# Set-up of the attention vectors: layer-two vector loaded by a broadcast DMA, layer-one vectors spread head by head, and the DVE projection order adjusted to match

A Trainium2 kernel in raw Bass, reviewed for correctness before it was run.

## The reference

~~~python
import numpy as np
import jax
import jax.numpy as jnp
def _softmax(x, axis=-1):
    return jax.nn.softmax(x, axis=axis)
def _gelu(x):
    return jax.nn.gelu(x, approximate=True)
def _silu(x):
    return jax.nn.silu(x)
def _sigmoid(x):
    return jax.nn.sigmoid(x)
def _layernorm(x, axis=-1, eps=1e-05):
    m = jnp.mean(x, axis=axis, keepdims=True)
    v = jnp.var(x, axis=axis, keepdims=True)
    return (x - m) / jnp.sqrt(v + eps)
def _scatter_add(tgt, idx, src, axis=0):
    return tgt.at[idx].add(src)
def _segment_sum(src, seg, n):
    return jax.ops.segment_sum(src, seg, n)
kernel_name = 'mk_adj_preln_d1_adj_r2_463647'
def setup_inputs(seed: int=0):
    np.random.seed(seed)
    _w = jnp.asarray
    def _rec_inputs():
        import jax
        import jax.numpy as jnp
        _gk = jax.random.key(seed)
        x = 7.22e-05 + 1 * jax.random.normal(jax.random.fold_in(_gk, 1), (64, 128, 256), jnp.float32)
        _w = (1.0 + jnp.arange(128, dtype=jnp.float32)) ** (-0.5)
        _w = _w / _w.mean()
        _pij = jnp.clip(0.03125 * _w[:, None] * _w[None, :], 0.0, 1.0)
        _a = jax.random.uniform(jax.random.fold_in(_gk, 2), (128, 128)) < _pij
        adj = _a.astype(jnp.int32)
        return (x, adj)
    x, adj = _rec_inputs()
    def _L0_gnn_setup():
        import jax, jax.numpy as jnp
        import numpy as np
        LEAKY_ALPHA = 0.01
        NEG_INF = -1000000000.0
        LN_EPS = 1e-05
        def _gat_heads(x, adj, W, a):
            O = W.shape[-1]
            Wh = jnp.einsum('bnf,hfo->bhno', x, W)
            f1 = jnp.einsum('bhno,ho->bhn', Wh, a[:, :O])
            f2 = jnp.einsum('bhno,ho->bhn', Wh, a[:, O:])
            e = f1[:, :, :, None] + f2[:, :, None, :]
            e = jnp.where(e > 0, e, LEAKY_ALPHA * e)
            e = jnp.where(adj[None, None] > 0, e, NEG_INF)
            attn = jax.nn.softmax(e, axis=-1)
            return jnp.einsum('bhnm,bhmo->bhno', attn, Wh)
        key = jax.random.key(seed)
        ks = jax.random.split(key, 10)
        B, N, F_in, F_hid, H, F_out, D_ff = (8, 1024, 256, 256, 4, 256, 256)
        s = 0.05
        return {'enc_inputs': jax.random.normal(ks[0], (B, N, F_in), jnp.float32), 'adj': jax.random.randint(ks[1], (N, N), 0, 2, jnp.int32), 'W_heads': jax.random.normal(ks[2], (H, F_in, F_hid), jnp.float32) * s, 'a_heads': jax.random.normal(ks[3], (H, 2 * F_hid), jnp.float32) * s, 'W_out': jax.random.normal(ks[4], (H * F_hid, F_out), jnp.float32) * s, 'a_out': jax.random.normal(ks[5], (2 * F_out,), jnp.float32) * s, 'w1': jax.random.normal(ks[6], (F_out, D_ff), jnp.float32) * s, 'b1': jnp.zeros((D_ff,), jnp.float32), 'w2': jax.random.normal(ks[7], (D_ff, F_out), jnp.float32) * s, 'b2': jnp.zeros((F_out,), jnp.float32), 'ln_gamma': jnp.ones((F_out,), jnp.float32), 'ln_beta': jnp.zeros((F_out,), jnp.float32)}
    _L0_gnn_all = _L0_gnn_setup()
    _L0_gnn_in = {k: v for k, v in _L0_gnn_all.items() if k in ('W_heads', 'a_heads', 'W_out', 'a_out', 'w1', 'b1', 'w2', 'b2', 'ln_gamma', 'ln_beta')}
    del _L0_gnn_all
    return {'x': x, 'adj': adj, 'L0_gnn_W_heads': _L0_gnn_in['W_heads'], 'L0_gnn_a_heads': _L0_gnn_in['a_heads'], 'L0_gnn_W_out': _L0_gnn_in['W_out'], 'L0_gnn_a_out': _L0_gnn_in['a_out'], 'L0_gnn_w1': _L0_gnn_in['w1'], 'L0_gnn_b1': _L0_gnn_in['b1'], 'L0_gnn_w2': _L0_gnn_in['w2'], 'L0_gnn_b2': _L0_gnn_in['b2'], 'L0_gnn_ln_gamma': _L0_gnn_in['ln_gamma'], 'L0_gnn_ln_beta': _L0_gnn_in['ln_beta']}
def reference(x, adj, L0_gnn_W_heads, L0_gnn_a_heads, L0_gnn_W_out, L0_gnn_a_out, L0_gnn_w1, L0_gnn_b1, L0_gnn_w2, L0_gnn_b2, L0_gnn_ln_gamma, L0_gnn_ln_beta):
    import jax
    import jax.numpy as jnp
    def _L0_gnn_ref(enc_inputs, adj, W_heads, a_heads, W_out, a_out, w1, b1, w2, b2, ln_gamma, ln_beta):
        import jax, jax.numpy as jnp
        import numpy as np
        LEAKY_ALPHA = 0.01
        NEG_INF = -1000000000.0
        LN_EPS = 1e-05
        def _gat_heads(x, adj, W, a):
            O = W.shape[-1]
            Wh = jnp.einsum('bnf,hfo->bhno', x, W)
            f1 = jnp.einsum('bhno,ho->bhn', Wh, a[:, :O])
            f2 = jnp.einsum('bhno,ho->bhn', Wh, a[:, O:])
            e = f1[:, :, :, None] + f2[:, :, None, :]
            e = jnp.where(e > 0, e, LEAKY_ALPHA * e)
            e = jnp.where(adj[None, None] > 0, e, NEG_INF)
            attn = jax.nn.softmax(e, axis=-1)
            return jnp.einsum('bhnm,bhmo->bhno', attn, Wh)
        B, N, _ = enc_inputs.shape
        h = jax.nn.elu(_gat_heads(enc_inputs, adj, W_heads, a_heads))
        h = jnp.transpose(h, (0, 2, 1, 3)).reshape(B, N, -1)
        out = _gat_heads(h, adj, W_out[None], a_out[None])[:, 0]
        out = jax.nn.elu(out)
        ffn = jnp.maximum(out @ w1 + b1, 0.0) @ w2 + b2
        y = ffn + out
        mu = jnp.mean(y, axis=-1, keepdims=True)
        var = jnp.var(y, axis=-1, keepdims=True)
        return (y - mu) / jnp.sqrt(var + LN_EPS) * ln_gamma + ln_beta
    h = jnp.maximum(_layernorm(x, axis=-1), 0.0)
    x = x + _L0_gnn_ref(h, adj, L0_gnn_W_heads, L0_gnn_a_heads, L0_gnn_W_out, L0_gnn_a_out, L0_gnn_w1, L0_gnn_b1, L0_gnn_w2, L0_gnn_b2, L0_gnn_ln_gamma, L0_gnn_ln_beta)
    return x
_drawn_inputs = setup_inputs
def setup_inputs(seed=0):
    import zlib
    import numpy as np
    out = dict(_drawn_inputs(seed))
    spreads = {'L0_gnn_b1': (0.0, 0.1),
     'L0_gnn_b2': (0.0, 0.1),
     'L0_gnn_ln_gamma': (1.0, 0.2),
     'L0_gnn_ln_beta': (0.0, 0.1)}
    factors = {}
    for name, (base, spread) in spreads.items():
        noise = np.random.default_rng([zlib.crc32(name.encode()), seed]).standard_normal(out[name].shape)
        drawn = base * np.exp(spread * noise) if base else spread * noise
        out[name] = jnp.asarray(drawn.astype(out[name].dtype))
    for name, factor in factors.items():
        out[name] = (out[name] * factor).astype(out[name].dtype)
    return out
~~~

## The kernel before

This version passed the check below.

Parts that the change does not touch are left out, as marked.

~~~python
from contextlib import ExitStack
import concourse.bass as bass
from concourse import mybir
F32 = mybir.dt.float32
F32R = mybir.dt.float32r
I32 = mybir.dt.int32
ALU = mybir.AluOpType
ACT = mybir.ActivationFunctionType
AX_X = mybir.AxisListType.X
BIG = float(2.0 ** 100)
ALPHA = 0.01
EPS = 1e-5
def gat_block(nc, x, adj, W_heads, a_heads, W_out, a_out, w1, b1, w2, b2, gamma, beta, out):
    B, N, F = x.shape
    H, _, O = W_heads.shape
    P = 128
    assert N == P and F == O == 2 * P and H == 4
    PAIRS = B // 2
    KC = F // P
    HC = H * O // P
    WC = H * O + 2 * H
    G = 3
    GW = WC // G
    F1, F2 = H * O, H * O + H
    WO = O + 2
    assert GW * G == WC and GW <= 512 and PAIRS % 2 == 0
    x_pairs = x.rearrange("(i b) n f -> i n b f", b=2)
    out_pairs = out.rearrange("(i b) n f -> i n b f", b=2)
    with ExitStack() as ctx:
        def sb(name, shape, dt=F32):
            return ctx.enter_context(nc.sbuf_tensor(name, [P] + shape, dt))
        def ps(name, banks):
            return ctx.enter_context(nc.psum_tensor(name, [P, banks, 512], F32))
        def sem(name):
            return ctx.enter_context(nc.semaphore(name))
        ident = sb("ident", [P])
        ident_r = sb("ident_r", [P], F32R)
        head_rows = sb("head_rows", [H, P], F32R)
        one_head_rows = sb("one_head_rows", [P], F32R)
        adj_sb = sb("adj_sb", [N], I32)
        mask = sb("mask", [N])
        wh_raw = sb("wh_raw", [KC, H * O])
        wh_hi = sb("wh_hi", [KC, WC], F32R)
        wh_lo = sb("wh_lo", [KC, WC], F32R)
        wo_raw = sb("wo_raw", [HC, O])
        wo_hi = sb("wo_hi", [HC, WO], F32R)
        wo_lo = sb("wo_lo", [HC, WO], F32R)
        w12_raw = sb("w12_raw", [2, KC, 256])
        w12_hi = sb("w12_hi", [2, KC, 256], F32R)
        w12_lo = sb("w12_lo", [2, KC, 256], F32R)
        a_row = sb("a_row", [H * 2 * O + 2 * O])
        ones = sb("ones", [P])
        wa = sb("wa", [KC, 2, H])
        woa = sb("woa", [HC, 2])
        b1_col = sb("b1_col", [KC])
        b2_b = sb("b2_b", [O])
        gamma_b = sb("gamma_b", [O])
        beta_b = sb("beta_b", [O])
        neg_half = sb("neg_half", [2])
        eps_row = sb("eps_row", [2])
        neg_one = sb("neg_one", [2])
        x_sb = sb("x_sb", [2, 2, F])
        stats1 = sb("stats1", [2, 6])
        mv1 = sb("mv1", [2, 2])
        veps1 = sb("veps1", [2])
        rstd1 = sb("rstd1", [2])
        nmean1 = sb("nmean1", [2])
        nbias1 = sb("nbias1", [2])
        hn = sb("hn", [2, F])
        hT_hi = sb("hT_hi", [KC, 2 * N], F32R)
        hT_lo = sb("hT_lo", [KC, 2 * N], F32R)
        wh = sb("wh", [2, 2, WC])
        f2_cols = sb("f2_cols", [2, P], F32R)
        f2_rows = sb("f2_rows", [2 * N], F32R)
        masked = sb("masked", [2, H, N])
        score = sb("score", [2, H, N])
        nmax_f2 = sb("nmax_f2", [2, H])
        nmax_s = sb("nmax_s", [2, H])
        nshift = sb("nshift", [2, H])
# ... lines 80 to 82 left out
        probT = sb("probT", [2, H, N])
        e1 = sb("e1", [2, HC * N])
        y1 = sb("y1", [2, HC * N])
        hc_hi = sb("hc_hi", [2, HC, N], F32R)
        hc_lo = sb("hc_lo", [2, HC, N], F32R)
        wh2 = sb("wh2", [2, WO])
        g_cols = sb("g_cols", [2, P], F32R)
# ... lines 90 to 100 left out
        o2 = sb("o2", [2, O])
        o2b = sb("o2b", [2, O])
        oT_hi = sb("oT_hi", [KC, 2 * N], F32R)
        oT_lo = sb("oT_lo", [KC, 2 * N], F32R)
        ff = sb("ff", [KC, 2 * N])
        ff_hi = sb("ff_hi", [KC, 2 * N], F32R)
        ff_lo = sb("ff_lo", [KC, 2 * N], F32R)
        y2 = sb("y2", [2, O])
        stats2 = sb("stats2", [2, 6])
        mv2 = sb("mv2", [2, 2])
        veps2 = sb("veps2", [2])
        rstd2 = sb("rstd2", [2])
        nmean2 = sb("nmean2", [2])
        nbias2 = sb("nbias2", [2])
        yn = sb("yn", [2, O])
        xr = sb("xr", [2, 2, F])
        xrb = sb("xrb", [2, F])
        yg = sb("yg", [2, O])
        out_sb = sb("out_sb", [2, F])
        wh_ps = ps("wh_ps", 2)
        at_ps = ps("at_ps", 2)
        sc_ps = ps("sc_ps", 2)
        mix_ps = ps("mix_ps", 1)
        ffn_ps = ps("ffn_ps", 1)
        at_v = at_ps[:, :, :].rearrange("p k c -> p (k c)")
        sc_v = sc_ps[:, :, :].rearrange("p k (h b m) -> p (k h) b m", h=2, b=2)
        sc_bank0, sc_bank1 = sc_ps[:, 0, :], sc_ps[:, 1, :]
        mix, ffn = mix_ps[:, 0, :], ffn_ps[:, 0, :]
        a_banks = [at_ps[:, 0, :], at_ps[:, 1, :], sc_bank0, sc_bank1, mix]
        scratch = [t[:, b, k * O:(k + 1) * O] for t in (e1, y1) for b in range(2) for k in range(HC * N // O)]
        hT_bank = wh_ps[:, 0, :]
        def halves(bank):
            return bank.rearrange("p (a c) -> p a c", a=2)
        adj_in = sem("adj_in")
        wh_in = sem("wh_in")
        wo_in = sem("wo_in")
        w12_in = sem("w12_in")
        rows_in = sem("rows_in")
        ident_zero = sem("ident_zero")
        ident_set = sem("ident_set")
        neg_set = sem("neg_set")
        cols_zero = sem("cols_zero")
        ident_r_set = sem("ident_r_set")
        head_rows_set = sem("head_rows_set")
        mask_set = sem("mask_set")
        a_in = sem("a_in")
        ones_set = sem("ones_set")
        a_spread = sem("a_spread")
        wa_set = sem("wa_set")
        wa_hi_set = sem("wa_hi_set")
        wa_lo_set = sem("wa_lo_set")
        wh_hi_set = sem("wh_hi_set")
        wh_lo_set = sem("wh_lo_set")
        woa_set = sem("woa_set")
        woa_hi_set = sem("woa_hi_set")
        woa_lo_set = sem("woa_lo_set")
        wo_hi_set = sem("wo_hi_set")
# ... lines 158 to 233 left out
        xr_in = [sem("xr_in_even"), sem("xr_in_odd")]
        xrb_set = sem("xrb_set")
        yg_set = sem("yg_set")
        out_set = sem("out_set")
        stored = sem("stored")
        def exists(p):
            return 0 <= p < PAIRS if isinstance(p, int) else True
        def later(p, first):
            return p >= first if isinstance(p, int) else True
        def count(per_pair, p, k):
            return p * per_pair + k
        def loaded(p, par):
            return (p - par) * 8 + 16
        FIRST, LAST = 4, PAIRS - 3
        UNROLL = 2
        LOOPED = (LAST + 1 - FIRST) // UNROLL * UNROLL
        def periods(eng, period):
            for i in range(FIRST):
                period(i, i % 2)
            with eng.Fori(0, LOOPED // UNROLL) as it:
                for i in range(FIRST, FIRST + UNROLL):
                    period(it * UNROLL + i, i % 2)
            for i in range(FIRST + LOOPED, PAIRS + 3):
                period(i, i % 2)
        block = ctx.enter_context(nc.Block())
        @block.sync
        def _(sp):
            sp.dma_start(x_sb[:, 0, :, :], x_pairs[0]).then_inc(x_in[0], 16)
            sp.dma_start(a_row[0:1, 0:H * 2 * O], a_heads.rearrange("(u h) c -> u (h c)", u=1)).then_inc(a_in, 16)
            sp.dma_start(a_row[0:1, H * 2 * O:], a_out.rearrange("(u c) -> u c", u=1)).then_inc(a_in, 16)
            for k in range(KC):
                sp.dma_start(wh_raw[:, k, :].rearrange("p (h o) -> p h o", h=H),
                             W_heads[:, k * P:(k + 1) * P, :].rearrange("h p o -> p h o")).then_inc(wh_in, 16)
            sp.dma_start(wo_raw[:, :, :], W_out.rearrange("(c p) o -> p c o", p=P)).then_inc(wo_in, 16)
            sp.dma_start(adj_sb[:, :], adj).then_inc(adj_in, 16)
            sp.dma_start(w12_raw[:, 0, :, :], w1.rearrange("(c p) o -> p c o", p=P)).then_inc(w12_in, 16)
            sp.dma_start(w12_raw[:, 1, :, :], w2.rearrange("(c p) o -> p c o", p=P)).then_inc(w12_in, 16)
            sp.dma_start(b1_col[:, :], b1.rearrange("(c p) -> p c", p=P), allow_slow_non_contiguous=True).then_inc(rows_in, 16)
            for row, src in ((b2_b, b2), (gamma_b, gamma), (beta_b, beta)):
                sp.dma_start(row[:, :], src.rearrange("(u c) -> u c", u=1).to_broadcast([P, O])).then_inc(rows_in, 16)
            def period(i, par):
                if exists(i + 1):
                    p = i + 1
                    if later(p, 2):
                        sp.wait_ge(hn_set, count(1, p - 2, 1))
                    sp.dma_start(x_sb[:, 1 - par, :, :], x_pairs[p]).then_inc(x_in[1 - par], 16)
                if exists(i - 2):
                    p = i - 2
                    if later(p, 2):
                        sp.wait_ge(xrb_set, count(1, p - 2, 1))
                    sp.dma_start(xr[:, par, :, :], x_pairs[p]).then_inc(xr_in[par], 16)
                if exists(i - 3):
                    p = i - 3
                    sp.wait_ge(out_set, count(1, p, 1))
                    sp.dma_start(out_pairs[p], out_sb[:, :, :]).then_inc(stored, 16)
            periods(sp, period)
            sp.wait_ge(stored, count(16, PAIRS, 0))
        @block.tensor
        def _(pe):
            def product(dst, w_hi, w_lo, m_hi, m_lo, hi_ready=None, lo_ready=None):
                n = len(w_hi)
                for c in range(n):
                    pe.matmul(dst, w_hi[c], m_hi[c], start=(c == 0), stop=False)
# ... lines 297 to 311 left out
            def project(p, b, g):
                if b == 0 and g == 0:
                    pe.wait_ge(hT_hi_set, count(1, p, 1))
                    pe.wait_ge(hT_lo_set, count(1, p, 1))
                if isinstance(p, int) and p == 0 and b == 0:
                    pe.wait_ge(wh_hi_set, g + 1)
                    pe.wait_ge(wh_lo_set, g + 1)
# ... lines 319 to 332 left out
            def rows_of_f2(p):
# ... lines 334 to 336 left out
                for b in range(2):
                    last = pe.matmul(sc_bank0[:, b * N:(b + 1) * N], f2_cols[:, b, :], ident_r[:, :],
                                     start=True, stop=True)
                last.then_inc(f2_rows_done, 1)
            def spread_f2(p):
                pe.wait_ge(f2_rows_set, count(1, p, 1))
                if later(p, 1):
                    pe.wait_ge(probT_set, count(2, p - 1, 2))
                if isinstance(p, int) and p == 0:
                    pe.wait_ge(head_rows_set, 2)
                for h in range(H):
                    last = pe.matmul(sc_ps[:, h // 2, (h % 2) * 2 * N:(h % 2 + 1) * 2 * N], head_rows[:, h, :],
                                     f2_rows[:, :], start=True, stop=True)
                last.then_inc(f2_bcast_done, 1)
            def transpose_prob(p, b):
                pe.wait_ge(prob_set, count(2, p, b + 1))
                if b == 0 and later(p, 1):
                    pe.wait_ge(g_rows_set, count(1, p - 1, 1))
                pe.wait_ge(masked_set, count(2, p, 2))
# ... lines 356 to 358 left out
            def attend(p, b, par):
# ... lines 360 to 362 left out
                if b == 1 or later(p, 1):
                    pe.wait_ge(y1_set, count(2, p, b))
                for c in range(HC):
                    last = pe.matmul(at_v[:, c * N:(c + 1) * N], wh[:, par, b, c * P:(c + 1) * P],
                                     probT[:, b, c // 2, :], start=True, stop=True)
                last.then_inc(at_done, 1)
            def project_out(p, b):
                pe.wait_ge(hc_hi_set, count(2, p, b + 1))
                if isinstance(p, int) and p == 0 and b == 0:
                    pe.wait_ge(wo_hi_set, 1)
                    pe.wait_ge(wo_lo_set, 1)
                    pe.wait_ge(woa_lo_set, 1)
                if b == 0 and later(p, 1):
                    pe.wait_ge(probT2_set, count(1, p - 1, 1))
                if b == 1:
                    pe.wait_ge(wh2_set, count(2, p, 1))
                product(mix[:, 0:WO],
                        [hc_hi[:, b, c, :] for c in range(HC)], [hc_lo[:, b, c, :] for c in range(HC)],
                        [wo_hi[:, c, :] for c in range(HC)], [wo_lo[:, c, :] for c in range(HC)],
                        lo_ready=lambda: pe.wait_ge(hc_lo_set, count(2, p, b + 1))).then_inc(wo_done, 1)
            def rows_of_g(p):
                pe.wait_ge(g_cols_set, count(1, p, 1))
                if not isinstance(p, int) or p + 1 < PAIRS:
                    pe.wait_ge(masked_set, count(2, p + 1, 2))
                for b in range(2):
                    last = pe.matmul(sc_bank0[:, b * N:(b + 1) * N], g_cols[:, b, :], ident_r[:, :],
                                     start=True, stop=True)
                last.then_inc(g_rows_done, 1)
            def spread_g(p):
                pe.wait_ge(g_rows_set, count(1, p, 1))
                pe.wait_ge(wh2_set, count(2, p, 2))
                pe.matmul(mix[:, 0:2 * N], one_head_rows[:, :], g_rows[:, :],
                          start=True, stop=True).then_inc(g_bcast_done, 1)
            def transpose_prob2(p):
                pe.wait_ge(exp2_set, count(1, p, 1))
                pe.wait_ge(masked2_set, count(1, p, 1))
                for b in range(2):
                    last = pe.transpose(mix[:, b * N:(b + 1) * N], prob2[:, b, :], ident[:, :])
                last.then_inc(probT2_done, 1)
            def attend2(p):
# ... lines 403 to 405 left out
                for b in range(2):
                    last = pe.matmul(ffn[:, b * O:(b + 1) * O], probT2[:, b, :], wh2[:, b, 0:O],
                                     start=True, stop=True)
                last.then_inc(at2_done, 1)
            def transpose_o(p):
                pe.wait_ge(o2_set, count(1, p, 1))
                for k in range(KC):
                    for b in range(2):
                        last = pe.transpose(ffn[:, (k * 2 + b) * N:(k * 2 + b + 1) * N],
                                            o2[:, b, k * P:(k + 1) * P], ident[:, :])
                last.then_inc(oT_done, 1)
            def feed_forward1(p):
                pe.wait_ge(oT_hi_set, count(1, p, 1))
                pe.wait_ge(oT_lo_set, count(1, p, 1))
                if isinstance(p, int) and p == 0:
                    pe.wait_ge(w12_hi_set, 1)
                    pe.wait_ge(w12_lo_set, 1)
                for c in range(KC):
                    cols = slice(c * P, (c + 1) * P)
                    last = product(ffn[:, c * 2 * N:(c + 1) * 2 * N],
                                   [w12_hi[:, 0, k, cols] for k in range(KC)], [w12_lo[:, 0, k, cols] for k in range(KC)],
                                   [oT_hi[:, k, :] for k in range(KC)], [oT_lo[:, k, :] for k in range(KC)])
                last.then_inc(ff1_done, 1)
            def feed_forward2(p):
                pe.wait_ge(ff_hi_set, count(KC, p, KC))
                pe.wait_ge(ff_lo0_set, count(1, p, 1))
                pe.wait_ge(ff_lo1_set, count(1, p, 1))
                for b in range(2):
                    t = slice(b * N, (b + 1) * N)
                    last = product(ffn[:, b * O:(b + 1) * O],
                                   [ff_hi[:, c, t] for c in range(KC)], [ff_lo[:, c, t] for c in range(KC)],
                                   [w12_hi[:, 1, c, :] for c in range(KC)], [w12_lo[:, 1, c, :] for c in range(KC)])
                last.then_inc(ff2_done, 1)
            def spread_a():
                pe.wait_ge(ones_set, 1)
                pe.wait_ge(a_in, 32)
                for q, bank in enumerate(a_banks):
                    last = pe.matmul(bank, ones[0:1, :], a_row[0:1, q * 2 * O:(q + 1) * 2 * O],
                                     start=True, stop=True)
                last.then_inc(a_spread, 1)
            spread_a()
            pe.wait_ge(ident_set, 1)
            transpose_h(0)
            pe.wait_ge(ident_r_set, 1)
            def period(i, par):
                N_, A, B_, C = exists(i + 1), exists(i), exists(i - 1), exists(i - 2)
                if A:
                    project(i, 0, 0)
                if C:
                    rows_of_g(i - 2)
                if A:
                    project(i, 0, 1)
                if C:
                    spread_g(i - 2)
                if B_:
                    transpose_prob(i - 1, 0)
                if A:
                    project(i, 0, 2)
                if B_:
                    attend(i - 1, 0, 1 - par)
                    transpose_prob(i - 1, 1)
                if C:
                    transpose_prob2(i - 2)
                if A:
                    project(i, 1, 0)
                    project(i, 1, 1)
                if C:
                    attend2(i - 2)
                if A:
                    project(i, 1, 2)
                if N_:
                    transpose_h(i + 1)
# ... lines 478 to 495 left out
        def _(act):
            def h_hi(p):
                act.wait_ge(hT_done, count(1, p, 1))
                if later(p, 1):
                    act.wait_ge(wh_done, count(6, p - 1, 6))
                act.activation(hT_hi[:, :, :].rearrange("p k t -> p (k t)"), hT_bank, ACT.Relu).then_inc(hT_hi_set, 1)
            def normalize1(p, par):
                act.wait_ge(nbias1_set, count(1, p, 1))
                if later(p, 1):
                    act.wait_ge(hT_done, count(1, p - 1, 1))
                for b in range(2):
                    last = act.activation(hn[:, b, :], x_sb[:, par, b, :], ACT.Identity,
                                          bias=nbias1[:, b:b + 1], scale=rstd1[:, b:b + 1])
                last.then_inc(hn_set, 1)
            def normalize2(p):
                act.wait_ge(nbias2_set, count(1, p, 1))
                if later(p, 1):
                    act.wait_ge(yg_set, count(1, p - 1, 1))
                for b in range(2):
                    last = act.activation(yn[:, b, :], y2[:, b, :], ACT.Identity,
                                          bias=nbias2[:, b:b + 1], scale=rstd2[:, b:b + 1])
                last.then_inc(yn_set, 1)
            normalize1(0, 0)
            act.wait_ge(wh_in, 16 * KC)
            for g in range(G):
                c = slice(g * GW, min((g + 1) * GW, H * O))
                act.copy(wh_hi[:, :, c], wh_raw[:, :, c]).then_inc(wh_hi_set, 1)
                if g == 1:
                    h_hi(0)
            act.wait_ge(wo_in, 16)
            act.copy(wo_hi[:, :, 0:O], wo_raw[:, :, :]).then_inc(wo_hi_set, 1)
            act.wait_ge(w12_in, 32)
            act.copy(w12_hi[:, :, :, :], w12_raw[:, :, :, :]).then_inc(w12_hi_set, 1)
            def copy_projection(p, b, g, par):
                act.wait_ge(wh_done, count(6, p, 3 * b + g + 1))
                if later(p, 2) and b == 0 and g == 1:
                    act.wait_ge(at_done, count(2, p - 2, 2))
                act.copy(wh[:, par, b, g * GW:(g + 1) * GW], wh_ps[:, (3 * b + g) % 2, 0:GW]).then_inc(wh_set, 1)
            def softmax_exp(p, b):
                act.wait_ge(nshift_set, count(2, p, b + 1))
                act.wait_ge(leaky_set, count(2, p, b + 1))
                if later(p, 1):
                    act.wait_ge(probT_done, count(2, p - 1, b + 1))
                for h in range(H):
                    last = act.activation(prob[:, b, h, :], masked[:, b, h, :], ACT.Exp,
                                          bias=nshift[:, b, h:h + 1], accum_out=psum_row[:, b, h:h + 1])
                last.then_inc(exp_set, 1)
            def softmax_exp2(p):
                act.wait_ge(nshift2_set, count(1, p, 1))
                act.wait_ge(leaky2_set, count(1, p, 1))
                if later(p, 1):
                    act.wait_ge(probT2_done, count(1, p - 1, 1))
                for b in range(2):
                    last = act.activation(prob2[:, b, :], masked2[:, b, :], ACT.Exp,
                                          bias=nshift2[:, b:b + 1], accum_out=psum_row2[:, b:b + 1])
                last.then_inc(exp2_set, 1)
            def copy_probT(p, b):
                act.wait_ge(probT_done, count(2, p, b + 1))
# ... lines 554 to 556 left out
            def copy_probT2(p):
                act.wait_ge(probT2_done, count(1, p, 1))
                if later(p, 1):
                    act.wait_ge(at2_done, count(1, p - 1, 1))
                act.copy(probT2[:, :, :].rearrange("p b m -> p (b m)"), mix[:, 0:2 * N]).then_inc(probT2_set, 1)
            def elu_exp(p, b):
                act.wait_ge(at_done, count(2, p, b + 1))
# ... lines 564 to 577 left out
            def copy_f2_rows(p):
                act.wait_ge(f2_rows_done, count(1, p, 1))
                if later(p, 1):
                    act.wait_ge(f2_bcast_done, count(1, p - 1, 1))
                act.copy(f2_rows[:, :], sc_bank0[:, 0:2 * N]).then_inc(f2_rows_set, 1)
            def copy_projection2(p, b):
                act.wait_ge(wo_done, count(2, p, b + 1))
                if later(p, 1):
                    act.wait_ge(at2_done, count(1, p - 1, 1))
                act.copy(wh2[:, b, :], mix[:, 0:WO]).then_inc(wh2_set, 1)
            def oT_hi_part(p):
                act.wait_ge(oT_done, count(1, p, 1))
# ... lines 590 to 592 left out
            def ff_relu(p):
                if isinstance(p, int) and p == 0:
                    act.wait_ge(rows_in, 64)
                if later(p, 1):
# ... lines 597 to 607 left out
            def period(i, par):
                N_, A, B_, C, D = (exists(i + 1), exists(i), exists(i - 1), exists(i - 2), exists(i - 3))
# ... lines 610 to 657 left out
        def _(dve):
# ... lines 659 to 686 left out
            def mask_f2(p, b):
# ... lines 688 to 690 left out
                dve.tensor_tensor(masked[:, b, :, :], sc_v[:, :, b, :],
                                  mask[:, :].rearrange("p (h m) -> p h m", h=1).to_broadcast([P, H, N]),
                                  ALU.add).then_inc(masked_set, 1)
            def max_f2(p, b):
                dve.wait_ge(masked_set, count(2, p, b + 1))
                dve.tensor_reduce(nmax_f2[:, b, :], masked[:, b, :, :], AX_X, ALU.max,
                                  negate=True).then_inc(nmax_f2_set, 1)
            def shift(p, b, par):
                dve.wait_ge(nmax_f2_set, count(2, p, b + 1))
# ... lines 700 to 734 left out
            def copy_g_rows(p):
                dve.wait_ge(g_rows_done, count(1, p, 1))
                if later(p, 1):
                    dve.wait_ge(g_bcast_done, count(1, p - 1, 1))
                dve.tensor_copy(g_rows[:, :], sc_bank0[:, 0:2 * N]).then_inc(g_rows_set, 1)
            def scores2(p):
                dve.wait_ge(g_bcast_done, count(1, p, 1))
                if later(p, 1):
                    dve.wait_ge(exp2_set, count(1, p - 1, 1))
                dve.tensor_tensor(masked2[:, :, :], mix[:, 0:2 * N].rearrange("p (b m) -> p b m", b=2),
                                  mask[:, :].rearrange("p (b m) -> p b m", b=1).to_broadcast([P, 2, N]),
                                  ALU.add).then_inc(masked2_set, 1)
                dve.wait_ge(masked2_set, count(1, p, 1))
                dve.tensor_reduce(nmax_f22[:, :], masked2[:, :, :], AX_X, ALU.max, negate=True).then_inc(nmax_f22_set, 1)
                dve.wait_ge(nmax_f22_set, count(1, p, 1))
                dve.tensor_tensor(nmax_s2[:, :], nmax_f22[:, :], wh2[:, :, O],
# ... lines 751 to 782 left out
                                  ALU.subtract).then_inc(ff_lo1_set, 1)
            def add_residual(p):
                dve.wait_ge(ff2_done, count(1, p, 1))
                dve.wait_ge(o2b_set, count(1, p, 1))
                dve.tensor_tensor(y2[:, :, :].rearrange("p b o -> p (b o)"), ffn,
                                  o2b[:, :, :].rearrange("p b o -> p (b o)"), ALU.add).then_inc(y2_set, 1)
            def statistics2(p):
                dve.wait_ge(y2_set, count(1, p, 1))
                for b in range(2):
                    last = dve.bn_stats(stats2[:, b, :], y2[:, b, :])
                last.then_inc(stats2_set, 1)
            def aggregate2():
                for b in range(2):
                    last = dve.bn_aggr(mv2[:, b, :], stats2[:, b, :])
                last.then_inc(mv2_set, 1)
            statistics1(0, 0)
            dve.wait_ge(stats1_set, 1)
            aggregate1()
            dve.wait_ge(ident_set, 1)
            dve.tensor_copy(ident_r[:, :], ident[:, :]).then_inc(ident_r_set, 1)
            for h in range(H):
                last = dve.tensor_tensor(head_rows[:, h, :], ident[:, h:h + 1].to_broadcast([P, P]),
                                         ident[:, H + h:H + h + 1].to_broadcast([P, P]), ALU.add)
            last.then_inc(head_rows_set, 1)
            dve.tensor_tensor(one_head_rows[:, :], ident[:, 0:1].to_broadcast([P, P]),
                              ident[:, 1:2].to_broadcast([P, P]), ALU.add).then_inc(head_rows_set, 1)
            def project_a(n, dst, weights, a_b):
                return dve.tensor_tensor_reduce(scratch[n], weights, a_b, 1.0, 0.0, ALU.mult, ALU.add, dst)
            dve.wait_ge(a_spread, 1)
            dve.wait_ge(wh_in, 16 * KC)
            for k in range(KC):
                for h in range(H):
                    for half in range(2):
                        project_a((k * H + h) * 2 + half, wa[:, k, half, h:h + 1], wh_raw[:, k, h * O:(h + 1) * O],
                                  a_banks[h][:, half * O:(half + 1) * O]).then_inc(wa_set, 1)
                if k == 0:
                    h_lo(0)
            dve.wait_ge(wa_set, KC * H * 2)
            wa_hi, wa_lo = wh_hi[:, :, H * O:WC], wh_lo[:, :, H * O:WC]
            wa_cols = wa[:, :, :, :].rearrange("p k a h -> p k (a h)")
            dve.tensor_copy(wa_hi, wa_cols).then_inc(wa_hi_set, 1)
            dve.wait_ge(wa_hi_set, 1)
            dve.tensor_tensor(wa_lo, wa_cols, wa_hi.bitcast(F32), ALU.subtract).then_inc(wa_lo_set, 1)
            dve.wait_ge(adj_in, 16)
            dve.tensor_scalar(mask[:, :], adj_sb[:, :], 0, -BIG, ALU.is_le, ALU.mult).then_inc(mask_set, 1)
            dve.wait_ge(mask_set, 1)
            dve.wait_ge(cols_zero, 2)
            def project_a_out(chunks):
                if 0 in chunks:
                    dve.wait_ge(wo_in, 16)
                for c in chunks:
                    for half in range(2):
                        project_a(c * 2 + half, woa[:, c, half:half + 1], wo_raw[:, c, :],
                                  a_banks[H][:, half * O:(half + 1) * O]).then_inc(woa_set, 1)
            def split_woa():
                dve.wait_ge(woa_set, 2 * HC)
                dve.tensor_copy(wo_hi[:, :, O:WO], woa[:, :, :]).then_inc(woa_hi_set, 1)
                dve.wait_ge(woa_hi_set, 1)
                dve.tensor_tensor(wo_lo[:, :, O:WO], woa[:, :, :], wo_hi[:, :, O:WO].bitcast(F32),
                                  ALU.subtract).then_inc(woa_lo_set, 1)
            def period(i, par):
                N_, A, B_, C, D = (exists(i + 1), exists(i), exists(i - 1), exists(i - 2), exists(i - 3))
                if C:
                    copy_g_rows(i - 2)
                if A:
                    copy_first_projection(i, par)
                if D:
                    add_residual(i - 3)
                if B_:
                    invert_sums(i - 1, 1)
                if C:
                    scores2(i - 2)
                if D:
                    statistics2(i - 3)
                if C:
                    leaky2(i - 2)
                if N_:
                    statistics1(i + 1, 1 - par)
                if D:
                    dve.wait_ge(stats2_set, count(1, i - 3, 1))
                if N_:
                    dve.wait_ge(stats1_set, count(1, i + 1, 1))
                if C:
                    invert_sums2(i - 2)
                if N_:
                    aggregate1()
                if D:
                    aggregate2()
                if B_:
                    clip_exp(i - 1, 0)
                    elu(i - 1, 0)
                if C:
                    elu2(i - 2)
                if isinstance(i, int) and i == 0:
                    project_a_out(range(0, 5))
                if A:
                    split_f2(i, par)
                if isinstance(i, int) and i == 0:
                    project_a_out(range(5, HC))
                    split_woa()
                if B_:
                    hc_lo_part(i - 1, 0)
                if N_:
                    h_lo(i + 1)
                if B_:
                    clip_exp(i - 1, 1)
                if C:
                    oT_lo_part(i - 2)
                if B_:
                    elu(i - 1, 1)
                if A:
                    mask_f2(i, 0)
                    mask_f2(i, 1)
                if B_:
                    hc_lo_part(i - 1, 1)
                if A:
                    max_f2(i, 0)
                if C:
                    ff_lo_part(i - 2)
                if A:
                    shift(i, 0, par)
                    leaky(i, 0)
                    max_f2(i, 1)
                if B_:
                    split_g(i - 1)
                if A:
                    shift(i, 1, par)
                    leaky(i, 1)
                    invert_sums(i, 0)
            periods(dve, period)
        @block.gpsimd
        def _(pool):
            def scale_and_bias(mv, veps, nmean, r, nbias, mv_set, veps_set, rstd_set, nbias_set, p):
# ... lines 916 to 928 left out
            def normalize_prob(p, b):
                pool.wait_ge(pinv_set, count(2, p, b + 1))
                pool.tensor_tensor(prob[:, b, :, :], prob[:, b, :, :],
                                   pinv[:, b, :].rearrange("p (h m) -> p h m", m=1).to_broadcast([P, H, N]),
                                   ALU.mult).then_inc(prob_set, 1)
            def add_f1(p, b, par):
                pool.wait_ge(masked_set, count(2, p, b + 1))
                pool.tensor_tensor(score[:, b, :, :], masked[:, b, :, :],
                                   wh[:, par, b, F1:F1 + H].rearrange("p (h m) -> p h m", m=1).to_broadcast([P, H, N]),
                                   ALU.add).then_inc(score_set, 1)
            def add_f1_layer2(p):
                pool.wait_ge(masked2_set, count(1, p, 1))
                pool.tensor_tensor(score2[:, :, :], masked2[:, :, :], wh2[:, :, O:O + 1].to_broadcast([P, 2, N]),
                                   ALU.add).then_inc(score2_set, 1)
            def add_b2(p):
# ... lines 944 to 946 left out
                pool.tensor_tensor(o2b[:, :, :], o2[:, :, :],
                                   b2_b[:, :].rearrange("p (b o) -> p b o", b=1).to_broadcast([P, 2, O]),
                                   ALU.add).then_inc(o2b_set, 1)
            def add_beta(p, par):
                pool.wait_ge(xr_in[par], loaded(p, par))
                pool.tensor_tensor(xrb[:, :, :], xr[:, par, :, :],
                                   beta_b[:, :].rearrange("p (b o) -> p b o", b=1).to_broadcast([P, 2, O]),
                                   ALU.add).then_inc(xrb_set, 1)
            def scale_gamma(p):
                pool.wait_ge(yn_set, count(1, p, 1))
                pool.tensor_tensor(yg[:, :, :], yn[:, :, :],
                                   gamma_b[:, :].rearrange("p (b o) -> p b o", b=1).to_broadcast([P, 2, O]),
                                   ALU.mult).then_inc(yg_set, 1)
            def add_up(p):
# ... lines 961 to 964 left out
                pool.tensor_tensor(out_sb[:, :, :], yg[:, :, :], xrb[:, :, :], ALU.add).then_inc(out_set, 1)
            pool.memset(ones[:, :], 1.0).then_inc(ones_set, 1)
            pool.memset(neg_half[:, :], -0.5).then_inc(neg_set, 1)
            pool.memset(eps_row[:, :], EPS).then_inc(neg_set, 1)
# ... lines 969 to 977 left out
            for g in range(G):
                c = slice(g * GW, min((g + 1) * GW, H * O))
                pool.wait_ge(wh_hi_set, g + 1)
                pool.tensor_tensor(wh_lo[:, :, c], wh_raw[:, :, c], wh_hi[:, :, c].bitcast(F32),
                                   ALU.subtract).then_inc(wh_lo_set, 1)
            pool.wait_ge(wo_hi_set, 1)
# ... lines 984 to 992 left out
            def period(i, par):
                N_, A, B_, C, D = (exists(i + 1), exists(i), exists(i - 1), exists(i - 2), exists(i - 3))
# ... lines 995 to 998 left out
                if N_:
                    scale_and_bias(mv1, veps1, nmean1, rstd1, nbias1, mv1_set, veps1_set, rstd1_set, nbias1_set, i + 1)
                if isinstance(i, int) and i == 0:
                    split_w12()
                if D:
# ... lines 1004 to 1020 left out
_INS = ['x', 'adj', 'L0_gnn_W_heads', 'L0_gnn_a_heads', 'L0_gnn_W_out', 'L0_gnn_a_out', 'L0_gnn_w1', 'L0_gnn_b1',
        'L0_gnn_w2', 'L0_gnn_b2', 'L0_gnn_ln_gamma', 'L0_gnn_ln_beta']
def kernel(**inputs):
# ... lines 1024 to 1028 left out
    for name in _INS:
        a = np.ascontiguousarray(inputs[name])
        arrays[f"in_{name}"] = a
        args.append(nc.dram_tensor(f"in_{name}", a.shape, mybir.dt.from_np(a.dtype), kind="ExternalInput").ap())
    out = nc.dram_tensor("out_0", inputs['x'].shape, F32, kind="ExternalOutput").ap()
# ... lines 1034 to 1037 left out
~~~

## The change

The change shortens the prologue. The layer-two attention vector is broadcast to all partitions by its own DMA, counted on `wo_in`, so it no longer goes through a PE matmul and the `mix` bank. The four layer-one head vectors are spread one bank at a time, each with its own `a_spread` increment, so DVE can begin head 0 early and PE can transpose the first pair between heads 1 and 2. In period 0 most of the layer-two projections run before `split_f2`, and the last chunk and the split move behind `h_lo(1)`.

~~~diff
--- before.py
+++ after.py
@@ -47,9 +47,10 @@
         wo_lo = sb("wo_lo", [HC, WO], F32R)
         w12_raw = sb("w12_raw", [2, KC, 256])
         w12_hi = sb("w12_hi", [2, KC, 256], F32R)
         w12_lo = sb("w12_lo", [2, KC, 256], F32R)
-        a_row = sb("a_row", [H * 2 * O + 2 * O])
+        a_row = sb("a_row", [H * 2 * O])
+        a_out_b = sb("a_out_b", [2 * O])
         ones = sb("ones", [P])
         wa = sb("wa", [KC, 2, H])
         woa = sb("woa", [HC, 2])
         b1_col = sb("b1_col", [KC])
@@ -125,9 +126,9 @@
         at_v = at_ps[:, :, :].rearrange("p k c -> p (k c)")
         sc_v = sc_ps[:, :, :].rearrange("p k (h b m) -> p (k h) b m", h=2, b=2)
         sc_bank0, sc_bank1 = sc_ps[:, 0, :], sc_ps[:, 1, :]
         mix, ffn = mix_ps[:, 0, :], ffn_ps[:, 0, :]
-        a_banks = [at_ps[:, 0, :], at_ps[:, 1, :], sc_bank0, sc_bank1, mix]
+        a_banks = [at_ps[:, 0, :], at_ps[:, 1, :], sc_bank0, sc_bank1]
         scratch = [t[:, b, k * O:(k + 1) * O] for t in (e1, y1) for b in range(2) for k in range(HC * N // O)]
         hT_bank = wh_ps[:, 0, :]
         def halves(bank):
             return bank.rearrange("p (a c) -> p a c", a=2)
@@ -258,14 +259,14 @@
         block = ctx.enter_context(nc.Block())
         @block.sync
         def _(sp):
             sp.dma_start(x_sb[:, 0, :, :], x_pairs[0]).then_inc(x_in[0], 16)
-            sp.dma_start(a_row[0:1, 0:H * 2 * O], a_heads.rearrange("(u h) c -> u (h c)", u=1)).then_inc(a_in, 16)
-            sp.dma_start(a_row[0:1, H * 2 * O:], a_out.rearrange("(u c) -> u c", u=1)).then_inc(a_in, 16)
+            sp.dma_start(a_row[0:1, :], a_heads.rearrange("(u h) c -> u (h c)", u=1)).then_inc(a_in, 16)
             for k in range(KC):
                 sp.dma_start(wh_raw[:, k, :].rearrange("p (h o) -> p h o", h=H),
                              W_heads[:, k * P:(k + 1) * P, :].rearrange("h p o -> p h o")).then_inc(wh_in, 16)
             sp.dma_start(wo_raw[:, :, :], W_out.rearrange("(c p) o -> p c o", p=P)).then_inc(wo_in, 16)
+            sp.dma_start(a_out_b[:, :], a_out.rearrange("(u c) -> u c", u=1).to_broadcast([P, 2 * O])).then_inc(wo_in, 16)
             sp.dma_start(adj_sb[:, :], adj).then_inc(adj_in, 16)
             sp.dma_start(w12_raw[:, 0, :, :], w1.rearrange("(c p) o -> p c o", p=P)).then_inc(w12_in, 16)
             sp.dma_start(w12_raw[:, 1, :, :], w2.rearrange("(c p) o -> p c o", p=P)).then_inc(w12_in, 16)
             sp.dma_start(b1_col[:, :], b1.rearrange("(c p) -> p c", p=P), allow_slow_non_contiguous=True).then_inc(rows_in, 16)
@@ -435,18 +436,18 @@
                     last = product(ffn[:, b * O:(b + 1) * O],
                                    [ff_hi[:, c, t] for c in range(KC)], [ff_lo[:, c, t] for c in range(KC)],
                                    [w12_hi[:, 1, c, :] for c in range(KC)], [w12_lo[:, 1, c, :] for c in range(KC)])
                 last.then_inc(ff2_done, 1)
-            def spread_a():
-                pe.wait_ge(ones_set, 1)
-                pe.wait_ge(a_in, 32)
-                for q, bank in enumerate(a_banks):
-                    last = pe.matmul(bank, ones[0:1, :], a_row[0:1, q * 2 * O:(q + 1) * 2 * O],
-                                     start=True, stop=True)
-                last.then_inc(a_spread, 1)
-            spread_a()
+            def spread_a(heads):
+                for h in heads:
+                    pe.matmul(a_banks[h], ones[0:1, :], a_row[0:1, h * 2 * O:(h + 1) * 2 * O],
+                              start=True, stop=True).then_inc(a_spread, 1)
+            pe.wait_ge(ones_set, 1)
+            pe.wait_ge(a_in, 16)
+            spread_a(range(0, 2))
             pe.wait_ge(ident_set, 1)
             transpose_h(0)
+            spread_a(range(2, H))
             pe.wait_ge(ident_r_set, 1)
             def period(i, par):
                 N_, A, B_, C = exists(i + 1), exists(i), exists(i - 1), exists(i - 2)
                 if A:
@@ -521,9 +522,9 @@
                 c = slice(g * GW, min((g + 1) * GW, H * O))
                 act.copy(wh_hi[:, :, c], wh_raw[:, :, c]).then_inc(wh_hi_set, 1)
                 if g == 1:
                     h_hi(0)
-            act.wait_ge(wo_in, 16)
+            act.wait_ge(wo_in, 32)
             act.copy(wo_hi[:, :, 0:O], wo_raw[:, :, :]).then_inc(wo_hi_set, 1)
             act.wait_ge(w12_in, 32)
             act.copy(w12_hi[:, :, :, :], w12_raw[:, :, :, :]).then_inc(w12_hi_set, 1)
             def copy_projection(p, b, g, par):
@@ -807,16 +808,16 @@
             dve.tensor_tensor(one_head_rows[:, :], ident[:, 0:1].to_broadcast([P, P]),
                               ident[:, 1:2].to_broadcast([P, P]), ALU.add).then_inc(head_rows_set, 1)
             def project_a(n, dst, weights, a_b):
                 return dve.tensor_tensor_reduce(scratch[n], weights, a_b, 1.0, 0.0, ALU.mult, ALU.add, dst)
-            dve.wait_ge(a_spread, 1)
             dve.wait_ge(wh_in, 16 * KC)
-            for k in range(KC):
-                for h in range(H):
+            for h in range(H):
+                dve.wait_ge(a_spread, h + 1)
+                for k in range(KC):
                     for half in range(2):
-                        project_a((k * H + h) * 2 + half, wa[:, k, half, h:h + 1], wh_raw[:, k, h * O:(h + 1) * O],
+                        project_a((h * KC + k) * 2 + half, wa[:, k, half, h:h + 1], wh_raw[:, k, h * O:(h + 1) * O],
                                   a_banks[h][:, half * O:(half + 1) * O]).then_inc(wa_set, 1)
-                if k == 0:
+                if h == 1:
                     h_lo(0)
             dve.wait_ge(wa_set, KC * H * 2)
             wa_hi, wa_lo = wh_hi[:, :, H * O:WC], wh_lo[:, :, H * O:WC]
             wa_cols = wa[:, :, :, :].rearrange("p k a h -> p k (a h)")
@@ -828,13 +829,13 @@
             dve.wait_ge(mask_set, 1)
             dve.wait_ge(cols_zero, 2)
             def project_a_out(chunks):
                 if 0 in chunks:
-                    dve.wait_ge(wo_in, 16)
+                    dve.wait_ge(wo_in, 32)
                 for c in chunks:
                     for half in range(2):
                         project_a(c * 2 + half, woa[:, c, half:half + 1], wo_raw[:, c, :],
-                                  a_banks[H][:, half * O:(half + 1) * O]).then_inc(woa_set, 1)
+                                  a_out_b[:, half * O:(half + 1) * O]).then_inc(woa_set, 1)
             def split_woa():
                 dve.wait_ge(woa_set, 2 * HC)
                 dve.tensor_copy(wo_hi[:, :, O:WO], woa[:, :, :]).then_inc(woa_hi_set, 1)
                 dve.wait_ge(woa_hi_set, 1)
@@ -873,18 +874,18 @@
                     elu(i - 1, 0)
                 if C:
                     elu2(i - 2)
                 if isinstance(i, int) and i == 0:
-                    project_a_out(range(0, 5))
+                    project_a_out(range(0, HC - 1))
                 if A:
                     split_f2(i, par)
-                if isinstance(i, int) and i == 0:
-                    project_a_out(range(5, HC))
-                    split_woa()
                 if B_:
                     hc_lo_part(i - 1, 0)
                 if N_:
                     h_lo(i + 1)
+                if isinstance(i, int) and i == 0:
+                    project_a_out(range(HC - 1, HC))
+                    split_woa()
                 if B_:
                     clip_exp(i - 1, 1)
                 if C:
                     oT_lo_part(i - 2)
~~~

## The check

The check is the build for the chip, then a run in the instruction-level simulator with its race detector on. The run must end, and the outputs must be finite and agree with the reference within bounds. The ways it can end:

A. it passes
B. a data race: two accesses to the same memory (SBUF, PSUM or DRAM) that nothing orders, a PSUM bank conflict among them
C. a semaphore race: a wait that different increments can meet, or an increment or clear that is not ordered with a wait and can change what the wait sees
D. deadlock or hang: instructions wait on each other for ever, whether the build finds the cycle, the simulator stops, or the run times out
E. NaN or inf turns up in an output or on the way
F. wrong values: finite, but they differ from the reference by more than the check allows
G. a read of memory that was never written or still holds another tile's data, or an access out of bounds
H. the build refuses the kernel: no space, an operand or instruction that the hardware rules do not allow, or a check of the builder such as low-precision accumulation
I. the chip stops the program with an error

## The review, before the run

**`a_spread`.** PE now increments once per head, four in total, in issue order. DVE waits with `dve.wait_ge(a_spread, h + 1)`, so values 1 to 4 each name one matmul. Head h is read only from `a_banks[h]`, which that matmul wrote. No other wait on it is visible.

**PSUM banks in the prologue.** Heads 0 and 1 use the two `at_ps` banks, heads 2 and 3 the two `sc_ps` banks, and `transpose_h(0)` uses `wh_ps` bank 0. While DVE reads head h, PE can be writing only a later head's bank or `wh_ps`. ACT's `h_hi(0)` reads `wh_ps`. No two engines share a bank without a wait.

**Reuse of those banks.**
- `sc_bank0` is next written by `rows_of_f2(0)`, whose input comes from DVE's `split_f2`. That follows `dve.wait_ge(wa_set, KC * H * 2)`, which is 16 for 16 projections.
- `at_ps` is next written by `attend(0, 0)`. That needs the transposed probabilities, hence `prob_set`, `pinv_set` and DVE's `invert_sums(0, 0)` at the end of period 0.
- `mix` is no longer used in set-up, so its first writer is `project_out(0, 0)` with a start flag.

**Deadlock in the prologue.** DVE runs heads 0 and 1, then `h_lo(0)`, then waits for `a_spread` 3. PE issues heads 0 and 1, `transpose_h(0)`, then heads 2 and 3. `transpose_h(0)` needs `hn`, which comes from statistics that DVE issued before the loop. `h_hi(0)` needs only `hT_done` and the weight copies. There is no cycle.

**Deadlock in period 0.** `split_woa` now follows `h_lo(1)`, which waits for PE's projections of pair 0 and `transpose_h(1)`. The only visible wait on `woa_lo_set` is in `project_out(0, 0)`, which cannot run before layer-one attention on pair 0. PE therefore reaches `transpose_h(1)` without it. This is the place that deserves the least trust, since parts of the PE, ACT and Pool periods are not shown.

**`wo_in`.** Two DMAs add 16 each, and both visible waits, on ACT and DVE, were raised to 32. Only the full total satisfies them, so partial completions of the two transfers cannot be mistaken for one finished load. Pool's shown wait before the low part is `wo_hi_set`, which follows ACT's wait. The second `project_a_out` call has no wait, but DVE already passed 32 in the first call.

**`a_in`.** One DMA remains and PE waits for 16, which matches.

**Scratch slots.** `scratch` has 2 × 2 × 4 = 16 entries. The new index `(h * KC + k) * 2 + half` runs over 0 to 15, each once. Layer two reuses 0 to 15 only after the `wa_set` wait. `split_woa` waits for `woa_set` 16 before DVE goes on to `invert_sums(0, 0)`. ACT's `elu_exp(0, 0)` into `e1` is downstream of that, so the later last chunk is still ordered with it.

**Coverage.** `range(0, 7)` and `range(7, 8)` cover the eight chunks once each. `wa[:, k, half, h]` is written for every k, half and head.

**Shapes and space.** `a_row` has 2048 columns and takes the whole flattened `a_heads`. `a_out_b` has 512 columns and uses the broadcast form already used for `b2`. SBUF use is unchanged at 2560 words per partition. `tensor_tensor_reduce` now has two SBUF inputs for layer two, both starting at partition 0, so the quadrant rule in the Trainium skill's "VectorE: DVE Perf Modes" is respected.

**Uninitialised reads.** PE reads only partition 0 of `a_row`. `a_out_b` is filled on all 128 partitions.

**Numerics.** Each dot product has the same operands and length, and the two halves keep their meaning. The layer-two vector now arrives without a matmul.

Chances: A 92%, B 2%, C 1%, D 2%, E 0.5%, F 1%, G 0.5%, H 0.5%, I 0.5%.

Forecast: A

## The result

The version passed the check.

## Which parts matter

Each of these was run through the same check:

- the change without its part at lines 129 to 263 (from `a_banks = [at_ps[:, 0, :], at_ps[:, 1, :], sc_bank0, sc_bank1, mix]`) of the kernel before: was refused by the build ("AssertionError: in_.size() = 512, out.size() = 0 in_.shape = (1, 512), out.shape = (1, 0) /   line 1036, in kernel: gat_block(nc, *args, out) /   line 260, in gat_block: @block.sync")
- the change without its part at lines 268 to 449 (from `sp.dma_start(adj_sb[:, :], adj).then_inc(adj_in, 16)`) of the kernel before: deadlocked ("DeadlockException: Deadlock detected! / simulate(): machine quiescent with 42 timeline(s) still parked — deadlock: /   core 0 I-153: parked on DeviceAcquire { device: Engine { engine: PE, component: WAIT_STAGE }, role: OTHER, parts: DeviceParts { mask: 65535, mode: 0 } }")
- the change without its part at lines 525 to 818 (from `act.wait_ge(wo_in, 16)`) of the kernel before: failed with a data race ("PsumBankConflict: PSUM bank conflict (core 0): DVE READ(at_ps) and the earlier PE WRITE(at_ps) both use PSUM bank 3, partitions 0-31, and nothing orders them: the earlier instruction is PE instruction #2 and engine DVE is only synchronized with PE instructions through #1. Two engines may not access one 2048-byte PSUM bank within the same 32-partition quadrant at the same time, reads included and whether or not their bytes overlap (here partitions 0-127 on PE and 0-127 on DVE): the bank is one single-ported RAM per partition and the hardware does not arbi")

## Why

The change makes three counts move together: `a_spread` goes from one increment to four, `a_in` from 32 to 16, and `wo_in` from 16 to 32. Each count agrees with its waits, and the new order adds no cycle.

**`a_spread`.** PE puts an increment on each matmul: `start=True, stop=True).then_inc(a_spread, 1)`. DVE waits with `dve.wait_ge(a_spread, h + 1)` before it reads `a_banks[h]`, so waits 1 to 4 name heads 0 to 3.

The third run keeps the per-head increments but brings back the single DVE wait `dve.wait_ge(a_spread, 1)` and the loop with `k` outside. It failed with "PSUM bank conflict (core 0): DVE READ(at_ps) and the earlier PE WRITE(at_ps) both use PSUM bank 3". The tensors are allocated as `wh_ps` (banks 0 and 1), then `at_ps` (2 and 3), so bank 3 is `at_ps[:, 1, :]`, the bank of head 1. DVE was synchronized through head 0 only. That run settles that a single wait for 1 is not enough here; a single wait for 4 was not run.

**`a_in` and `wo_in`.** One DMA adds 16 to `a_in`, and PE waits with `pe.wait_ge(a_in, 16)`. `W_out` and `a_out_b` each add 16 to `wo_in`, and both ACT and DVE wait for 32.

The second run brings back the old `spread_a`, and by its range also takes out the `a_out_b` load. In that hybrid SP issues one load on `a_in`, worth 16, and has no more. PE's first work is `spread_a()`, which then waits at `pe.wait_ge(a_in, 32)`. SP holds no further increment, so PE waits for ever. The code of ACT and DVE also has waits for 32 on `wo_in` with only 16 coming, but neither engine reaches them here: ACT stops in `h_hi(0)` for `hT_done` and DVE at its wait for `a_spread` 1. The tool printed a deadlock with a PE entry parked; only one of its 42 entries is shown.

**`a_row` and its loads.** `a_row` now has 2048 columns. The first run keeps the old second load, `a_row[0:1, H * 2 * O:]`, and the build refuses it because the destination is empty: "out.shape = (1, 0)".

**Bank reuse.** `transpose_h(0)` sits between heads 1 and 2 on PE. It writes `wh_ps`, while DVE's projections of heads 0 and 1 read `at_ps`. Heads 2 and 3 carry no wait of their own, and `transpose_h(0)` ahead of them depends on DVE through the statistics, which DVE issues before these projections, so DVE may stop in `h_lo(0)` without blocking them. Before `rows_of_f2(0)` writes `sc_bank0` again, its input must come from `split_f2`, which DVE issues after `dve.wait_ge(wa_set, KC * H * 2)`, that is 16.

**Scratch.** `(h * KC + k) * 2 + half` takes 0 to 15 once each, and `scratch` has 16 entries. An index that repeated would put two DVE writes in one slot, with no wait on the first before the second (not run).

**Period 0.** On DVE, `copy_first_projection(0)`, `statistics1(1)` and `aggregate1()` come before the seven layer-two chunks, so in the code shown PE's projections and `transpose_h(1)` have what DVE owes them. The last chunk and `split_woa()` follow `h_lo(1)`. The visible PE wait on `woa_lo_set` is in `project_out(0, 0)`, behind layer-one attention of pair 0. A PE wait on `woa_lo_set` ahead of `transpose_h(1)` would close a cycle with `h_lo(1)` (not run).

**Not settled.** No run leaves out the period-0 move alone; only the passing run covers it. Nor does a run isolate the waits of 32 on `wo_in`. The third run restored ACT's wait of 16, but the bank conflict was what it reported.

## On a chip

A simulator pass leaves open whether the shorter prologue saves time on a chip, since no timing is shown. Nothing shown is a chip run. The PSUM page of the Trainium skill says the hardware does not arbitrate a shared bank and quadrant, so on a chip it is the wait on `a_spread` per head that keeps DVE's reads of `a_banks` from colliding with the matmuls that fill those banks.

## The review in hindsight

The forecast of A was right. The step that decided it was pairing each increment with its wait: "values 1 to 4 each name one matmul" for `a_spread`, the raised total of 32 on `wo_in`, and the single load behind `pe.wait_ge(a_in, 16)`. Two of the runs with a part left out broke such pairs: a bank conflict on head 1's bank when DVE's wait went back to 1, and a deadlock when PE's side went back to the old counts and the `a_out_b` load was left out.

The review gave its least trust to the move of `split_woa` behind `h_lo(1)`. It argued that point through `project_out(0, 0)`, and said that parts of the periods were missing. That caution was fair, and no run isolates the move. No step of the review is contradicted by the runs.

## What to carry to other kernels

When one completion count is split into several, check every consumer's wait value against the item it reads: a wait of 1 left behind let DVE read a PSUM bank with nothing to order the read after PE's write. When a load is moved from one semaphore to another, recount both totals, because a wait left at the old larger total deadlocks. When a buffer shrinks, look for slices that start at or past its new end, since the build refused an empty destination here.
